# A change to a kernel

A Trainium2 kernel in raw Bass. Each change is traced through the code before it is run; then its result is given, and at the end why.

## The inputs

From the reference program:

~~~python
kernel_name = 'mk_xattn_ffn_d2_seqx_r8_a9e6c0'
~~~

The reference program's inputs, by name, type and shape:

~~~text
x: float32 [32, 128, 128]
ctx_1024: float32 [32, 120, 128]
mask_BxS2_bk0: bool [32, 120]
mask_1x1xSxS2_ik0: int32 [1, 1, 128, 120]
L0_xattn_ln_x_w: float32 [128]
L0_xattn_ln_x_b: float32 [128]
L0_xattn_ln_l_w: float32 [128]
L0_xattn_ln_l_b: float32 [128]
L0_xattn_Wq: float32 [128, 512]
L0_xattn_Wkv: float32 [128, 1024]
L0_xattn_q_scale: float32 [64]
L0_xattn_k_scale: float32 [64]
L0_xattn_Wo: float32 [512, 128]
L0_xattn_ln_o_w: float32 [128]
L0_xattn_ln_o_b: float32 [128]
L0_ffn_Wm: float32 [1536, 128]
L0_ffn_Wp: float32 [128, 1536]
L0_ffn_Wc1: float32 [32, 128]
L0_ffn_Wc2: float32 [1536, 32]
L1_xattn_w_q: float32 [128, 128]
L1_xattn_w_k: float32 [128, 128]
L1_xattn_w_v: float32 [128, 128]
L1_xattn_w_o: float32 [128, 128]
L1_ffn_g1: float32 [128]
L1_ffn_Wq: float32 [128, 128]
L1_ffn_Wdkv: float32 [128, 64]
L1_ffn_Wuk: float32 [64, 128]
L1_ffn_Wuv: float32 [64, 128]
L1_ffn_Wo: float32 [128, 128]
L1_ffn_g2: float32 [128]
L1_ffn_gate_w: float32 [128, 8]
L1_ffn_w1: float32 [8, 128, 256]
L1_ffn_w2: float32 [8, 256, 128]
~~~

## The kernel

This version passes the check below. Parts that the changes do not touch are left out, as marked.

~~~python
from contextlib import ExitStack, contextmanager
import concourse.bass as bass
from concourse import mybir
ALU = mybir.AluOpType
ACT = mybir.ActivationFunctionType
AX = mybir.AxisListType
F32 = mybir.dt.float32
BF16 = mybir.dt.bfloat16
I32 = mybir.dt.int32
U32 = mybir.dt.uint32
U8 = mybir.dt.uint8
P = 128
B = 32
D = 128
C = 120
# ... lines 16 to 25 left out
def wait(eng, sem, value):
    if isinstance(value, int) and value <= 0:
        return
    eng.wait_ge(sem, value)
# ... lines 30 to 32 left out
    def sem(name):
        given.append(nc.alloc_semaphore(f"{phase}_{name}"))
        return given[-1]
# ... lines 36 to 38 left out
def mega_kernel(nc, x_in, ctx_in, ctxT_in, keep_in, qk_mask_in, cols_in, lnow_in, lnob_in, wq0_in, wkv0_in, wo0_in,
# ... lines 40 to 42 left out
    with ctx:
        def sb(name, shape, dt=F32, stack=ctx):
            return stack.enter_context(nc.sbuf_tensor(name, shape, dt))
        X = sb("X", [P, B, D])
# ... lines 47 to 54 left out
        ident = sb("ident", [P, P])
# ... lines 56 to 71 left out
        psum = ctx.enter_context(nc.psum_tensor("psum", [P, 8, 512], F32))
        l0_attention(nc, psum, X, stats6, mean, rstd, mhalf, small, ident, ident_bf, ones, cols,
                     later_weights, x_in, cols_in, ctx_in, keep_in, lnow_in, lnob_in, wq0_in, wkv0_in, wo0_in)
        pooledT = sb("pooledT", [D, B])
        router = dict(same_entry=sb("same_entry", [P, P]), earlier=sb("earlier", [P, P]), history=sb("history", [P, Q4]),
# ... lines 77 to 83 stand in the diff
        moments_of = (stats6, mean, rstd, mhalf, small)
        l0_ffn(nc, "ffn", psum, X, X2, X3, *moments_of, ident, ones, ffn_weights, router, shared, True)
        attention16(nc, "l1", True, psum, X2, X2, *moments_of, ident, ident_bf, cols, l1_weights, mla_weights, shared, ctxT_in, None,
                    router, search)
        moe_weights = dict(w1=sb("w1", [D, 8, 256]), w2=sb("w2", [P, 16, D]), gate=sb("gate", [D, 8]))
        attention16(nc, "mla", False, psum, X2, X3, *moments_of, ident, ident_bf, cols, mla_weights, None, shared, None,
                    [(moe_weights["w1"], w1_in), (moe_weights["w2"], w2_in.rearrange("(c p) d -> p c d", p=P)),
                     (moe_weights["gate"], gate_in)], None, None)
        moe(nc, "moe", psum, X2, X3, stats6, mean, rms, mhalf, small, ident, ones, cols, moe_weights, out, router, search)
        flag = nc.values_load(router["done"][0:1, 0:1], min_val=0, max_val=1)
# ... lines 94 to 112 left out
def there(n):
    return not isinstance(n, int) or 0 <= n < B
def l0_attention(nc, psum, X, stats6, mean, rstd, mhalf, small, ident, ident_bf, ones, cols,
                 later_weights, x_in, cols_in, ctx_in, keep_in, lnow_in, lnob_in, wq_in, wkv_in, wo_in):
    H, HD = 8, 64
    K = C + P
    INNER = H * HD
    LNX_W, LNX_B, LNL_W, LNL_B, QS, KS = (cols[:, i:i + 1] for i in range(6))
    with ExitStack() as sems, ExitStack() as st:
        def sb(name, shape, dt=F32):
            return st.enter_context(nc.sbuf_tensor(name, shape, dt))
        sem = sems.enter_context(signals(nc, "l0"))
# ... lines 125 to 140 left out
        QT = [sb(f"QT{i}", [P, 4, P]) for i in range(2)]
# ... lines 142 to 147 left out
        zeroed = sem("zeroed")
# ... lines 149 to 158 left out
        with nc.Block() as block:
            @block.sync
            def _(sp):
                x_view = x_in.rearrange("b t d -> t b d")
                c_view = ctx_in.rearrange("b t d -> t b d")
                for g in range(NG):
                    sp.dma_start(X[:, g * GB:(g + 1) * GB, :], x_view[:, g * GB:(g + 1) * GB, :]).then_inc(x_loaded[g], 16)
# ... lines 166 to 170 left out
                sp.dma_start(lnow[:, :], lnow_in.broadcast_to([P, D])).then_inc(weights_loaded, 16)
                sp.dma_start(lnob[:, :], lnob_in.broadcast_to([P, D])).then_inc(weights_loaded, 16)
# ... lines 173 to 251 left out
        sum_repeated, r_turned, r_copied, pv_done, out_scaled = (
            by_unit(n) for n in ("sum_repeated", "r_turned", "r_copied", "pv_done", "out_scaled"))
        n_max = [sb(f"l_n_max{u}", [P, 4]) for u in range(2)]
        sums = [sb(f"l_sums{u}", [P, 4]) for u in range(2)]
        r_sums = [sb(f"l_r_sums{u}", [P, 4]) for u in range(2)]
        probs = [sb(f"l_probs{u}", [P, 4, K]) for u in range(2)]
        probsT = [sb(f"l_probsT{u}", [P, 2, 4, P]) for u in range(2)]
        r_wide = [sb(f"r_wide{u}", [P, 4, HD]) for u in range(2)]
        r_spread = sb("r_spread", [P, 2, P])
        outT = sb("outT", [P, 4, P])
# ... lines 262 to 270 left out
        with nc.Block() as block:
# ... lines 272 to 387 left out
                def body(n, par):
                    values_x(n + 1)
                    scores(n, 1, par)
                    project(n - 1)
                    turn_inputs(n + 2)
                    turn_probs0(n, 0)
                    turn_probs1(n, 0)
                    project_kc(n + 2)
                    turn_sums(n, 0)
                    project_q(n + 2)
                    multiply_v(n, 0, par)
                    turn_probs0(n, 1)
                    turn_kc(n + 1)
                    project_kl(n + 2)
                    turn_probs1(n, 1)
                    turn_kl(n + 1)
                    turn_q(n + 1)
                    multiply_v(n, 1, par)
                    turn_sums(n, 1)
                    values_c(n + 2)
                    scores(n + 1, 0, 1 - par)
# ... lines 409 to 476 left out
                def body(n, par):
                    copy_values_c(n + 1, 1 - par)
                    exponentials(n, 0)
                    take_projection(n - 1)
                    make_kvT(n + 2)
                    copy_pt0(n, 0)
                    copy_values_x(n + 1, 1 - par)
                    exponentials(n, 1)
                    copy_sums(n, 0)
                    copy_part(n + 2, 1, "kc_proj", "kc_copied", 6, C)
                    copy_part(n + 2, 0, "q_proj", "q_copied", 7, P)
                    copy_pt0(n, 1)
                    copy_kcT(n + 1, 1 - par)
                    copy_part(n + 2, 2, "kl_proj", "kl_copied", 7, P)
                    square_qk(n + 2)
                    copy_qT(n + 1, 1 - par)
                    copy_sums(n, 1)
                run_steps(act, body)
            @block.vector
            def _(dve):
# ... lines 497 to 530 left out
                def invert_sums(n, u):
                    if there(n):
                        wait(dve, exp_done[u], n + 1)
                        wait(dve, sum_repeated[u], n)
                        dve.reciprocal(r_sums[u][:, :], sums[u][:, :]).then_inc(sum_inverted[u], 1)
                        wait(dve, sum_inverted[u], n + 1)
                        wait(dve, r_turned[u], n)
                        dve.tensor_copy(r_wide[u][:, :, :].rearrange("p (j r) w -> p j r w", r=2),
                                        r_sums[u][:, :].rearrange("p (r j) -> p j r", r=2).unsqueeze(3).broadcast_to([P, 2, 2, HD])
                                        ).then_inc(sum_repeated[u], 1)
# ... lines 541 to 572 left out
                def body(n, par):
                    norm_inputs(n + 2)
                    maximum(n, 1)
                    invert_sums(n, 0)
                    y_moments(n - 1)
                    copy_pt1(n, 0)
                    scale_out(n, 0)
                    invert_sums(n, 1)
                    copy_pt1(n, 1)
                    copy_kl(n + 1, 1 - par)
                    copy_qT(n + 1, 1 - par)
                    sum_squares(n + 2)
                    y_normalize(n - 1)
                    maximum(n + 1, 0)
                    scale_out(n, 1)
                    x_moments(n - 2)
                run_steps(dve, body)
            @block.gpsimd
            def _(pool):
                def invert_norms(m):
                    if there(m):
                        wait(pool, s["ss_ready"], m + 1)
                        wait(pool, s["normed"], m)
                        pool.tensor_tensor(r_norm[:, :], ssm[:, :], mhalf[:, 0:3 * H], ALU.pow).then_inc(s["norm_inverted"], 1)
                def norm_qk(m):
                    if there(m):
# ... lines 599 to 601 left out
                        pool.tensor_tensor(qkn[:, :, :].rearrange("p a (h d) -> p (a h) d", d=HD),
                                           qk[:, :, :].rearrange("p a (h d) -> p (a h) d", d=HD),
                                           r_norm[:, :].unsqueeze(2).broadcast_to([P, 3 * H, HD]), ALU.mult).then_inc(s["normed"], 1)
# ... lines 605 to 618 left out
                def add_to_x(n):
                    if there(n):
# ... lines 621 to 623 left out
                        pool.tensor_tensor(row(X, n), row(X, n), y_wb[:, :], ALU.add).then_inc(s["x_added"], 1)
# ... lines 625 to 629 left out
                def body(n, par):
                    weigh(n - 2)
                    copy_keep(n + 2, par)
                    invert_deviation(n - 1)
                    add_to_x(n - 2)
                    invert_norms(n + 2)
                    norm_qk(n + 2)
                    later_scales(n)
# ... lines 638 to 643 left out
def l0_ffn(nc, phase, psum, X, X2, XN, stats6, mean, rstd, mhalf, small, ident, ones, weights, router, shared, first_only):
    with ExitStack() as sems, ExitStack() as st:
        def sb(name, shape, dt=F32):
            return st.enter_context(nc.sbuf_tensor(f"{phase}_{name}", shape, dt))
# ... lines 648 to 653 left out
        with signals(nc, phase) as sem:
            var_ready, router_consts = sem("var_ready"), sem("router_consts")
            powed, moments_step, x_stats = sem("powed"), sem("moments_step"), sem("x_stats")
            with nc.Block() as block:
                @block.vector
                def _(dve):
                    if not first_only:
                        for b in range(B):
                            dve.bn_stats(stats6[:, b, :], X[:, b, :]).then_inc(x_stats, 1)
# ... lines 663 to 678 left out
        ffn_step(nc, phase, psum, bufs, X, X, X2, XN, stats6, mean, (rstd, small, mhalf), wm, wp, None, pooledT, ident, None, 1,
                 constants, router, shared)
        if not first_only:
            route(nc, phase, psum, pooledT, wc1, wc2, same_entry, earlier, history, maskT, done, ident, ones, None, 1)
            for step in (2, 3):
                ffn_step(nc, phase, psum, bufs, XN, X, X2, XN, stats6, None, None, wm, wp, maskT, pooledT, ident, done, step)
                if step == 2:
# ... lines 686 to 702 stand in the diff
    pool.affine_select(out=own_rows[:, :], in_=own_rows[:, :], compare_op=ALU.is_ge, fill=0.0, base=0,
                       pattern=[[-8, 16]], channel_multiplier=1).then_inc(selected, 1)
    n = 2
    pool.wait_ge(selected, n)
    pool.affine_select(out=own_rows[:, :], in_=own_rows[:, :], compare_op=ALU.is_ge, fill=0.0, base=7,
# ... lines 708 to 724 left out
    for i in range(2):
        pool.tensor_tensor(pairs[:, i, :], own_rows[:, 8 * i:8 * i + 4], own_rows[:, 8 * i + 4:8 * i + 8], ALU.add).then_inc(selected, 1)
    pool.wait_ge(selected, n + 2)
    pool.tensor_tensor(own_slots[:, :], pairs[:, 0, :], pairs[:, 1, :], ALU.add).then_inc(selected, 1)
    n += 3
    for bias in (shared["l1_bias"], shared["mla_bias"]):
        for b in range(1, 4):
            for c in range(4):
                r = (c + b) % 4
                pool.wait_ge(selected, n)
                pool.tensor_copy(bias[32 * r:32 * r + 32, b, :], bias[32 * c:32 * c + 32, 0, :]).then_inc(selected, 1)
# ... lines 736 to 757 left out
def ffn_step(nc, phase, psum, bufs, SRC, X, X2, XN, stats6, mean, scales, wm, wp, maskT, pooledT, ident, done, step,
# ... lines 759 to 762 left out
    with ExitStack() as sems, ExitStack() as st:
        sem = sems.enter_context(signals(nc, f"{phase}_step{step}"))
# ... lines 765 to 769 left out
        multiplied = [sem(f"multiplied{f}") for f in range(chunks)]
# ... lines 771 to 778 left out
        zeroed, selected = sem("zeroed"), sem("selected")
# ... lines 780 to 807 left out
            def body(g, first=False, final=False):
                wait(pe, in_copied, g + 1)
                up(g, 0)
                up(g, 1)
                if not first:
                    turn_back(g - 1)
                for f in range(chunks):
                    if f + 2 < chunks:
                        up(g, f + 2)
                    if f == chunks - 2 and not final:
                        turn_in(g + 1)
                    down(g, f)
# ... lines 820 to 832 left out
            def body(g, final=False):
                if maskT is None:
                    for f in range(0, chunks, 2):
                        wait(act, hidden[f], g + 1)
                        before, back = last_in_ring(f, 4)
                        wait(act, multiplied[before], g + 1 - back)
                        act.activation(hT[f % 4][:, :], psum[:, f % ring, :], ACT.Relu).then_inc(activated[f], 1)
                if not final:
                    copy_in(g + 1)
                wait(act, multiplied[chunks - 1], g + 1)
                wait(act, out_turned, g)
                wait(act, out_summed, g)
                act.copy(yT[:, :], psum[:, 4, :]).then_inc(out_copied, 1)
# ... lines 846 to 900 left out
            def body(g, first=False, final=False):
                for k, f in enumerate(range(1, chunks, 2) if maskT is None else range(chunks)):
                    activate(g, f)
                    if k == 0 and not final:
                        load_in(g + 1)
                if not first:
                    write_out(g - 1)
                pool_out(g)
# ... lines 909 to 920 left out
def route(nc, phase, psum, pooledT, wc1, wc2, same_entry, earlier, history, maskT, done, ident, ones, flag, step):
    with ExitStack() as sems, ExitStack() as st:
        def sb(name, shape, dt=F32):
            return st.enter_context(nc.sbuf_tensor(f"{phase}_{name}_{step}", shape, dt))
        sem = sems.enter_context(signals(nc, f"{phase}_route{step}"))
# ... lines 926 to 953 left out
        totalled = sem("totalled")
# ... lines 955 to 962 left out
        def _(pe):
            with where_not_done(pe, flag):
                pe.matmul(psum[0:32, 0, 0:B], wc1[:, :], pooledT[:, :], start=True, stop=True).then_inc(z_done, 1)
                pe.wait_ge(z_taken, 1)
                for q in range(4):
                    mm = pe.matmul(psum[32 * q:32 * q + 32, 1, 0:Q4], zr[:, :], wc2[:, q * Q4:(q + 1) * Q4], start=True, stop=True)
# ... lines 969 to 991 left out
        def _(dve):
# ... lines 993 to 997 left out
            with where_not_done(dve, flag):
# ... lines 999 to 1001 left out
                dve.tensor_scalar(hit[:, :], logits[:, :], 0.0, None, ALU.is_ge, ALU.add, accum_out=count[:, 0:1]).then_inc(counted, 1)
# ... lines 1003 to 1005 left out
                dve.wait_ge(totalled, 1)
# ... lines 1007 to 1012 left out
                def count_trials(base, trials, round_):
# ... lines 1014 to 1016 left out
                    for d in range(trials):
                        c = dve.tensor_scalar(hits[d][:, :], u[:, :], trial[:, d:d + 1].bitcast(F32), None, ALU.is_ge, ALU.add,
                                              accum_out=count[:, d:d + 1])
                    c.then_inc(counted, 1)
                    dve.wait_ge(totalled, round_ + 2)
                    dve.tensor_scalar(enough[:, 0:trials], psum[:, 2, 0:trials], wanted[:, :], None, ALU.is_ge, ALU.add,
                                      accum_out=digit[:, :]).then_inc(dve_step, 1)
# ... lines 1024 to 1041 left out
                dve.tensor_scalar(hit[:, :], logits[:, :], threshold[:, :], None, ALU.is_gt, ALU.add,
                                  accum_out=count[:, 0:1]).then_inc(counted, 1)
                dve.wait_ge(totalled, DIGITS + 3)
# ... lines 1045 to 1053 left out
                dve.tensor_scalar(combined[:, :], hit[:, :], 1.0, None, ALU.mult, ALU.add, accum_out=count[:, 0:1]).then_inc(mask_ready, 1)
# ... lines 1055 to 1062 left out
    return dict(zr=sb("zr", [32, B]), logits=sb("logits", [P, Q4]), u=sb("u", [P, Q4]), bits=sb("bits", [P, Q4], I32),
                key=sb("key", [P, Q4]), low=sb("low", [P, Q4]), low_here=sb("low_here", [P, Q4]), above=sb("above", [P, Q4]),
                tried=sb("tried", [P, 3, Q4], BF16), count=sb("count", [P, 3]), totals=sb("totals", [P, 12]), digit4=sb("digit4", [P, 1]),
                offsets=sb("offsets", [P, 3]), bias=sb("trial_bias", [P, 3]), below=sb("below", [P, 1]), below4=sb("below4", [P, 1]), four=sb("four", [P, 1]), per_unit=sb("per_unit", [P, 1]),
                positive=sb("positive", [P, 1]), sign=sb("sign", [P, 1]), wanted=sb("wanted", [P, 1]), high=sb("high", [P, 1]),
                ints=sb("ints", [P, 4], I32), low_found=sb("low_found", [P, 1]), threshold=sb("threshold", [P, 1]),
# ... lines 1069 to 1089 left out
def attention16(nc, kind, l1, psum, XI, XO, stats6, mean, rstd, mhalf, small, ident, ident_bf, cols,
                weights, joined_from, shared, ctxT_in, moe_weights, router, search):
    H, HD = 16, 8
    K = C if l1 else P
    G1 = cols[:, 6:7]
    steps = run_round_steps if router else lambda eng, body: run_steps(eng, lambda n, par: body(n, par, None))
    with ExitStack() as sems, ExitStack() as st:
        def sb(name, shape, dt=F32):
# ... lines 1098 to 1104 stand in the diff
        var_ready = sem("var_ready")
        w_turned, w_copied, w_joined = sem("w_turned"), sem("w_copied"), sem("w_joined")
        z_done, z_taken, logits_done, counted_first, totalled_first, search_step = (
            sem(n) for n in ("z_done", "z_taken", "logits_done", "counted_first", "totalled_first", "search_step"))
        with nc.Block() as block:
            if joined_from:
                @block.tensor
                def _(pe):
                    pe.matmul(psum[0:32, 0, 0:B], router["wc1"][:, :], router["pooledT"][:, :], start=True, stop=True).then_inc(z_done, 1)
                    pe.transpose(psum[0:LAT, 6, 0:D], joined_from["wdkv"][:, :], ident[:, :]).then_inc(w_turned, 1)
                    pe.wait_ge(z_taken, 1)
                    for q in range(4):
                        mm = pe.matmul(psum[32 * q:32 * q + 32, 1, 0:Q4], search["zr"][:, :], router["wc2"][:, q * Q4:(q + 1) * Q4],
                                       start=True, stop=True)
                    mm.then_inc(logits_done, 1)
                    pe.wait_ge(w_copied, 1)
                    pe.matmul(psum[:, 7, 0:D], shared["wdkvT"][:, :], joined_from["wk"][:, :], start=True, stop=True)
                    pe.matmul(psum[:, 7, D:2 * D], shared["wdkvT"][:, :], joined_from["wv"][:, :], start=True, stop=True).then_inc(w_joined, 1)
                    pe.wait_ge(counted_first, 1)
                    pe.matmul(psum[:, 2, 0:1], router["same_entry"][:, :], search["count"][:, 0:1], start=True, stop=True).then_inc(totalled_first, 1)
                @block.scalar
                def _(act):
# ... lines 1127 to 1129 left out
                    act.copy(shared["wdkvT"][:, :], psum[0:LAT, 6, 0:D]).then_inc(w_copied, 1)
# ... lines 1131 to 1133 left out
            def _(dve):
# ... lines 1135 to 1139 left out
                if router:
# ... lines 1141 to 1148 left out
                    dve.tensor_scalar(t["hit"][:, :], t["logits"][:, :], 0.0, None, ALU.is_ge, ALU.add,
                                      accum_out=t["count"][:, 0:1]).then_inc(counted_first, 1)
# ... lines 1151 to 1177 left out
        qT = sb("qT", [P, P])
        kT = [sb(f"kT{i}", [P, K]) for i in range(2)]
        QX = [sb(f"QX{i}", [P, 4, P]) for i in range(2)]
# ... lines 1181 to 1187 stand in the diff
        z_turned = sem("z_turned")
        z_copied = sem("z_copied")
        x_out_made = sem("x_out_made")
# ... lines 1191 to 1199 left out
        b_shifted = sem("b_shifted")
        a_exp_done = sem("a_exp_done")
        b_exp_done = sem("b_exp_done")
# ... lines 1203 to 1210 stand in the diff
        c_loaded = [sem(f"c_loaded{i}") for i in range(2)]
        moe_weights_loaded = sem("moe_weights_loaded")
        tried = sem("tried")
        totalled = sem("totalled")
# ... lines 1215 to 1222 left out
        def round_there(k):
            return router and (not isinstance(k, int) or 0 <= k < 2 * ROUNDS)
# ... lines 1225 to 1232 left out
        def copy_group(copy, eng, n, g):
            if there(n):
                wait(eng, turned[g], n + 1)
                wait(eng, multiplied[g], n)
                copy(probsT[0:K, g, :, :], psum[0:K, 4 + g % 2, :].rearrange("k (j q) -> k j q", j=4)).then_inc(copied[g], 1)
        def copy_values(copy, eng, m, par):
            if there(m):
                wait(eng, k_copied, m + 1)
                wait(eng, multiplied[3], m - 1)
                placed = V[par][0:K, :].rearrange("k (s c) -> k s c", s=4)[:, :, 0:P].rearrange("k s (t w) -> k s t w", w=32)
                copy(placed[:, :, :, 0:HD],
                     psum[0:K, 7, 3 * P:4 * P].rearrange("k (s t d) -> k s t d", s=4, d=HD)).then_inc(v_copied, 1)
        with nc.Block() as block:
            @block.tensor
            def _(pe):
                def turn_input(m):
                    if there(m):
# ... lines 1250 to 1253 left out
                        pe.transpose(psum[:, 7, 0:P], zn[:, :], ident[:, :]).then_inc(z_turned, 1)
# ... lines 1255 to 1264 left out
                def scores(n, par):
                    if there(n):
# ... lines 1267 to 1269 left out
                        wait(pe, a_exp_done, n)
# ... lines 1271 to 1277 left out
                        for s in range(4):
                            for t in range(4):
                                mm = pe.matmul(psum[:, t, s * K:(s + 1) * K], QX[par][32 * t:32 * t + 32, s, :],
                                               kT[par][32 * t:32 * t + 32, :], start=False, stop=(s == 3),
                                               skip_group_check=True)
                        mm.then_inc(scored, 1)
                def turn_group(n, par, g):
                    if there(n):
                        wait(pe, a_exp_done if g < 2 else b_exp_done, n + 1)
                        wait(pe, copied[(g + 2) % 4], n if g < 2 else n + 1)
                        for j in range(4):
                            tr = pe.transpose(psum[0:K, 4 + g % 2, j * P:(j + 1) * P], probs[par][:, 4 * g + j, :], ident[:, :])
                        tr.then_inc(turned[g], 1)
                def multiply_v(n, par, g):
                    if there(n):
                        wait(pe, copied[g], n + 1)
                        if g == 0:
# ... lines 1295 to 1306 stand in the diff
                        pe.matmul(psum[:, 6, 2 * P:3 * P], outT[:, :], wo[:, :], start=True, stop=True).then_inc(projected, 1)
                def total_trials(k):
                    if round_there(k):
                        wait(pe, tried, k + 1)
                        pe.matmul(psum[:, 6, 3 * P:3 * P + 12], router["same_entry"][:, :],
                                  search["count"][:, :].unsqueeze(2).broadcast_to([P, 3, 4]), start=True, stop=True).then_inc(totalled, 1)
                def body(n, par, k):
                    turn_group(n - 1, 1 - par, 3)
                    turn_input(n + 1)
                    project(n - 2)
                    turn_group(n - 1, 1 - par, 2)
                    project_qkv(n + 1, 1 - par)
                    multiply_v(n - 1, 1 - par, 0)
                    multiply_v(n - 1, 1 - par, 1)
                    turn_group(n, par, 1)
                    multiply_v(n - 1, 1 - par, 2)
# ... lines 1323 to 1328 stand in the diff
            @block.scalar
            def _(act):
                def copy_q(m):
                    if there(m):
                        wait(act, qkv_proj, m + 1)
                        wait(act, q_spread, m)
                        act.mul(qT[:, :], psum[:, 7, P:2 * P], float(HD) ** -0.5).then_inc(q_copied, 1)
                def copy_k(m, par):
                    if there(m):
                        wait(act, qkv_proj, m + 1)
                        wait(act, scored, m - 1)
                        act.copy(kT[par][:, :], psum[:, 7, 2 * P:2 * P + K]).then_inc(k_copied, 1)
                def exp_a(n, par):
# ... lines 1342 to 1350 stand in the diff
                        wait(act, b_shifted, n + 1)
                        act.activation(probs[par][:, 8:16, :], probs[par][:, 8:16, :], ACT.Exp).then_inc(b_exp_done, 1)
                def try_number(k, d):
                    if round_there(k):
# ... lines 1355 to 1358 left out
                        c = act.activation(search["tried"][:, d, :], search["key"][:, :], ACT.Sign, bias=search["bias"][:, d:d + 1],
                                           scale=search["per_unit"][:, :], accum_out=search["count"][:, d:d + 1])
                        if d == 2:
                            c.then_inc(tried, 1)
                def body(n, par, k):
                    copy_q(n + 1)
                    copy_group(act.copy, act, n - 1, 2)
                    copy_k(n + 1, 1 - par)
                    if router and par == 0:
                        try_number(k - 1, 2)
                    exp_b(n, par)
                    if router and par == 1:
                        try_number(k, 0)
                        try_number(k, 1)
                    copy_group(act.copy, act, n, 0)
                    exp_a(n + 1, 1 - par)
                steps(act, body)
            @block.vector
            def _(dve):
                def max_a(n, par):
                    if there(n):
                        wait(dve, scored, n + 1)
                        dve.tensor_reduce(n_max[par][:, 0:8].rearrange("p (c j) -> p c j", c=2),
                                          psum[:, 0:2, 0:4 * K].rearrange("p c (j k) -> p c j k", k=K), AX.X, ALU.max,
                                          negate=True).then_inc(max_a_taken, 1)
                def max_b(n, par):
                    if there(n):
                        wait(dve, scored, n + 1)
                        dve.tensor_reduce(n_max[par][:, 8:16].rearrange("p (c j) -> p c j", c=2),
                                          psum[:, 2:4, 0:4 * K].rearrange("p c (j k) -> p c j k", k=K), AX.X, ALU.max,
                                          negate=True).then_inc(max_b_taken, 1)
                def shift_b(n, par):
                    if there(n):
# ... lines 1392 to 1411 stand in the diff
                        if not l1:
                            wait(dve, x_out_made, n + 1)
                        dve.tensor_tensor(row(XO, n), psum[:, 6, 2 * P:3 * P], row(XO, n), ALU.add).then_inc(projection_added, 1)
                def take_stats(n):
                    if there(n):
                        wait(dve, projection_added, n + 1)
                        dve.bn_stats(row(stats6, n), row(XO, n)).then_inc(x_stats, 1)
                def read_digit(k):
                    if round_there(k):
                        wait(dve, totalled, k + 1)
                        wait(dve, below_made, k)
                        dve.tensor_scalar(search["totals"][:, :], psum[:, 6, 3 * P:3 * P + 12], search["wanted"][:, :], None, ALU.is_ge,
                                          ALU.add, accum_out=search["digit4"][:, :]).then_inc(digit_read, 1)
                def second_half():
                    t = search
# ... lines 1427 to 1433 left out
                    dve.tensor_tensor(t["key"][:, :], t["low_here"][:, :], t["above"][:, :], ALU.add)
                    first_trials(dve, t).then_inc(halved, 1)
                def body(n, par, k):
                    copy_input(dve, n + 1)
# ... lines 1438 to 1450 stand in the diff
                    max_a(n + 1, 1 - par)
                    if router and par == 0 and isinstance(k, int) and k == ROUNDS:
                        second_half()
                steps(dve, body)
                dve.wait_ge(x_stats, B)
            @block.gpsimd
            def _(pool):
                def centre(m):
                    if there(m):
                        wait(pool, z_made, m)
                        if not l1:
                            wait(pool, x_out_made, m)
                        pool.tensor_tensor(centred[:, :], row(XI, m), mean[:, entries(m)].broadcast_to([P, D]),
                                           ALU.subtract).then_inc(x_centred, 1)
                def norm_input(m):
                    if there(m):
                        wait(pool, x_centred, m + 1)
                        wait(pool, z_turned, m)
                        pool.tensor_tensor(zn[:, :], centred[:, :], (rstd if l1 else scale)[:, entries(m)].broadcast_to([P, D]),
                                           ALU.mult).then_inc(z_made, 1)
                def norm_output(m):
                    if there(m) and not l1:
                        wait(pool, x_centred, m + 1)
                        pool.tensor_tensor(row(XO, m), centred[:, :], rstd[:, entries(m)].broadcast_to([P, D]),
                                           ALU.mult).then_inc(x_out_made, 1)
                def spread_q(m, par):
                    if there(m):
                        wait(pool, q_copied, m + 1)
                        wait(pool, scored, m - 1)
                        pool.tensor_tensor(QX[par][:, :, :], qT[:, :].unsqueeze(1).broadcast_to([P, 4, P]),
                                           own_slots[:, :].unsqueeze(2).broadcast_to([P, 4, P]), ALU.mult).then_inc(q_spread, 1)
                def next_trials(k):
                    if round_there(k):
# ... lines 1484 to 1490 left out
                        pool.tensor_tensor(t["bias"][:, :], t["offsets"][:, :], t["below"][:, :].broadcast_to([P, 3]), ALU.add).then_inc(bias_made, 1)
# ... lines 1492 to 1495 left out
                def later_scales(n):
                    if isinstance(n, int) and n < 2:
                        some = slice(FIRST + 7 * (n + 2), FIRST + 7 * (n + 3))
# ... lines 1499 to 1511 stand in the diff
                steps(pool, body)
            if moe_weights:
# ... lines 1514 to 1529 left out
def moe(nc, phase, psum, X2, X3, stats6, mean, rms, mhalf, small, ident, ones, cols, weights, out, router, search):
    NE, HID, HALVES = 8, 256, 2
    G2 = cols[:, 7:8]
    N = GB * P
    with ExitStack() as sems, ExitStack() as st:
        def sb(name, shape, dt=F32):
            return st.enter_context(nc.sbuf_tensor(f"{phase}_{name}", shape, dt))
        sem = sems.enter_context(signals(nc, phase))
# ... lines 1538 to 1569 left out
        RING = 4
# ... lines 1571 to 1588 left out
        with nc.Block() as block:
            @block.tensor
            def _(pe):
# ... lines 1592 to 1597 left out
                def ask_gate(g, par):
                    wait(pe, s["h_copied"], g + 1)
                    wait(pe, s["logits_copied"], g)
                    for b in range(GB):
                        mm = pe.matmul(psum[:, 1, b * NE:(b + 1) * NE], hT[par][:, b * P:(b + 1) * P], gate[:, :],
                                       start=True, stop=True)
                    mm.then_inc(s["gated"], 1)
# ... lines 1605 to 1610 left out
                def down(g, e):
# ... lines 1612 to 1614 left out
                    for b in range(GB):
                        for half in range(HALVES):
                            i = 2 * e + half
                            mm = pe.matmul(psum[:, 5 + e % 2, b * D:(b + 1) * D], hid[i % RING][:, b * P:(b + 1) * P], w2[:, i, :],
# ... lines 1619 to 1628 left out
                def body(g, par, final=False):
                    for i in range(NC_):
                        up(g, par, i)
                        if i % 2 == 1 and i >= 3:
                            down(g, (i - 3) // 2)
                        if router and isinstance(g, int) and g == 0 and i == 9:
                            total_ends()
                        if router and final and i == 1:
                            total_gain()
                        if i == 7 and not final:
                            turn_input(g + 1)
                        if i == 9 and not final:
                            ask_gate(g + 1, 1 - par)
                    down(g, NE - 1)
# ... lines 1643 to 1659 left out
                def body(g, par, final=False):
                    for i in range(NC_):
                        wait(act, hidden[i], g + 1)
                        if i >= RING:
                            wait(act, expert[(i - RING) // 2], g + 1)
                        else:
                            wait(act, expert[(NC_ - RING + i) // 2], g)
                        act.activation(hid[i % RING][:, :], psum[:, 2 + i % BANKS, :], ACT.Silu).then_inc(activated[i], 1)
                        if i == 7 and not final:
                            copy_h(g + 1, 1 - par)
                        if i == 13 and not final:
                            squash(g + 1)
# ... lines 1672 to 1679 left out
            def _(dve):
# ... lines 1681 to 1728 left out
                def count_ends():
                    t = search
                    dve.tensor_scalar(t["equal"][:, :], t["logits"][:, :], t["threshold"][:, :], None, ALU.is_equal, ALU.add,
                                      accum_out=t["final_count"][:, 1:2])
                    dve.tensor_scalar(t["hit"][:, :], t["logits"][:, :], t["threshold"][:, :], None, ALU.is_gt, ALU.add,
                                      accum_out=t["final_count"][:, 0:1]).then_inc(ends_counted, 1)
# ... lines 1735 to 1795 left out
                def body(g, par, final=False):
                    a = acc[par]
                    xs = entries(g * GB, GB)
                    wait(pool, stored[par], 8 * GB * (g - par))
                    pool.tensor_tensor(a[:, :, :], X2[:, xs, :], X3[:, xs, :], ALU.add).then_inc(s["x_summed"], 1)
                    wait(pool, s["x_summed"], g + 1)
                    for e in range(NE):
                        wait(pool, weighted[e], g + 1)
                        if e:
                            wait(pool, summed[e - 1], g + 1)
                        pool.tensor_tensor(a[:, :, :], a[:, :, :], prod[e % 2][:, :, :], ALU.add).then_inc(summed[e], 1)
# ... lines 1807 to 1859 left out
~~~

## The check

Each version is built for the chip and then run in the instruction-level simulator with its race detector on. The run must end, and the outputs must be finite and agree with the reference within bounds. A version can fail by a data race, a semaphore race, a deadlock, NaN or inf, wrong values, a read of memory that it has not written, or a refusal by the build. The simulator fills memory that was never written with NaN and refuses most reads of bytes that still belong to an earlier tile. The race detector takes semaphore waits and drains, with what follows from them, as order. Queue order serves between TensorE's matmuls and transposes, except in the row-tile case below; on another engine it does not order a compute instruction's write after an earlier compute instruction's read, whatever the distance. It also counts as data races, when nothing orders them, two engines on one PSUM bank and 32-partition quadrant, reads included; two matmuls from different row tiles of one tiling mode into one bank and quadrant; and two Pool instructions in which different Q7 cores both read or both write the same 16 partitions, the cores being counted from each operand's start partition. A wait on an engine's compute instruction covers its earlier compute instructions. Most reads of SBUF or PSUM bytes last written under another tensor's name are refused, padding included.

## Change 1, to the kernel above

~~~diff
--- before.py
+++ after.py
@@ -77,7 +77,7 @@
                       maskT=sb("maskT", [P, 3, P]), done=sb("done", [P, 1], I32), wc1=ffn_weights["wc1"], wc2=ffn_weights["wc2"],
                       pooledT=pooledT)
         search = search_tiles(sb)
-        shared = dict(V=[sb(f"V{i}", [P, 4 * (P + 8)]) for i in range(2)], ONE=sb("ONE", [P, 4 * (32 + 8)]),
+        shared = dict(V=[sb(f"V{i}", [P, 4 * (P + 8)]) for i in range(2)],
                       own_rows=sb("own_rows", [P, 16]), row_pairs=sb("row_pairs", [P, 2, 4]), own_slots=sb("own_slots", [P, 4]),
                       l1_bias=sb("l1_bias", [P, 4, C], BF16), mla_bias=sb("mla_bias", [P, 4, P], BF16), l1_mask=l1_weights["mask"],
                       wdkvT=sb("wdkvT", [LAT, D]), joined=sb("joined", [D, 2, D]))
@@ -686,17 +686,14 @@
                     route(nc, phase, psum, pooledT, wc1, wc2, same_entry, earlier, history, maskT, done, ident, ones, done, step)
 def make_constants(pool, router, shared, zeroed, selected):
     same_entry, earlier = router["same_entry"], router["earlier"]
-    own_rows, pairs, own_slots, ONE, bias = (shared[k] for k in ("own_rows", "row_pairs", "own_slots", "ONE", "mla_bias"))
+    own_rows, pairs, own_slots, bias = (shared[k] for k in ("own_rows", "row_pairs", "own_slots", "mla_bias"))
     pool.memset(same_entry[:, :], 0.0).then_inc(zeroed, 1)
     pool.memset(earlier[:, :], 0.0).then_inc(zeroed, 1)
     pool.memset(own_rows[:, :], 1.0).then_inc(zeroed, 1)
     pool.memset(bias[:, 0, :], 0.0).then_inc(zeroed, 1)
-    pool.memset(ONE[:, :], 0.0).then_inc(zeroed, 1)
     for q in range(2):
         pool.memset(shared["V"][q][:, :], 0.0)
-    pool.wait_ge(zeroed, 5)
-    for slot in range(4):
-        pool.memset(ONE[:, slot * 40:slot * 40 + 8], 1.0)
+    pool.wait_ge(zeroed, 4)
     n = 0
     pool.affine_select(out=bias[:, 0, :], in_=bias[:, 0, :], compare_op=ALU.is_ge, fill=-1e9, base=0,
                        pattern=[[-1, P]], channel_multiplier=1).then_inc(selected, 1)
@@ -1098,7 +1095,7 @@
             return st.enter_context(nc.sbuf_tensor(f"{kind}_{name}", shape, dt))
         sem = sems.enter_context(signals(nc, kind))
         wq, wk, wv, wo = (weights[k] for k in ("wq", "wk", "wv", "wo"))
-        V, ONE, own_slots, joined = (shared[k] for k in ("V", "ONE", "own_slots", "joined"))
+        V, own_slots, joined = (shared[k] for k in ("V", "own_slots", "joined"))
         bias = shared["l1_bias" if l1 else "mla_bias"]
         scale = sb("scale", [P, B])
         step = sem("moments_step")
@@ -1181,7 +1178,9 @@
         n_max = [sb(f"n_max{i}", [P, H]) for i in range(2)]
         probs = [sb(f"probs{i}", [P, H, K]) for i in range(2)]
         probsT = sb("probsT", [P, 4, 4, P])
-        r_sums = sb("r_sums", [P, P])
+        sums = [sb(f"sums{i}", [P, H]) for i in range(2)]
+        r_sums = sb("r_sums", [P, H])
+        r_spread = sb("r_spread", [P, P])
         outT = sb("outT", [P, P])
         x_centred = sem("x_centred")
         z_made = sem("z_made")
@@ -1203,8 +1202,11 @@
         turned = [sem(f"turned{g}") for g in range(4)]
         copied = [sem(f"copied{g}") for g in range(4)]
         multiplied = [sem(f"multiplied{g}") for g in range(4)]
+        b_summed = sem("b_summed")
         sums_inverted = sem("sums_inverted")
         out_scaled = sem("out_scaled")
+        inverses_turned = sem("inverses_turned")
+        inverses_copied = sem("inverses_copied")
         projected = sem("projected")
         projection_added = sem("projection_added")
         x_stats = sem("x_stats")
@@ -1295,12 +1297,15 @@
                             wait(pe, v_copied, n + 1)
                             wait(pe, projection_added, n)
                         for tile in range(4):
-                            pe.matmul(psum[32 * tile:32 * tile + 32, 6, 0:P], V[par][0:K, g * P + 32 * tile:g * P + 32 * tile + 32],
+                            mm = pe.matmul(psum[32 * tile:32 * tile + 32, 6, 0:P], V[par][0:K, g * P + 32 * tile:g * P + 32 * tile + 32],
                                       probsT[0:K, g, tile, :], start=(g == 0), stop=(g == 3), skip_group_check=True)
-                        for tile in range(4):
-                            mm = pe.matmul(psum[32 * tile:32 * tile + 32, 6, P:2 * P], ONE[0:K, 32 * g:32 * g + 32],
-                                           probsT[0:K, g, tile, :], start=False, stop=(g == 3), skip_group_check=True)
                         mm.then_inc(multiplied[g], 1)
+                def turn_inverses(n):
+                    if there(n):
+                        wait(pe, sums_inverted, n + 1)
+                        pe.transpose(psum[:, 6, P:2 * P],
+                                     r_sums[:, :].rearrange("p (s t) -> p t s", t=4).unsqueeze(3).broadcast_to([P, 4, 4, HD]),
+                                     ident[:, :]).then_inc(inverses_turned, 1)
                 def project(n):
                     if there(n):
                         wait(pe, out_scaled, n + 1)
@@ -1323,6 +1328,7 @@
                     multiply_v(n - 1, 1 - par, 3)
                     if router and par == 0:
                         total_trials(k - 1)
+                    turn_inverses(n - 1)
                     scores(n + 1, 1 - par)
                     turn_group(n, par, 0)
                 steps(pe, body)
@@ -1342,9 +1348,10 @@
                     if there(n):
                         wait(act, max_a_taken, n + 1)
                         wait(act, turned[1], n - 1)
+                        wait(act, sums_inverted, n - 1)
                         for h in range(8):
                             e = act.activation(probs[par][:, h, :], psum[:, h // 4, (h % 4) * K:(h % 4 + 1) * K], ACT.Exp,
-                                               bias=n_max[par][:, h:h + 1])
+                                               bias=n_max[par][:, h:h + 1], accum_out=sums[par][:, h:h + 1])
                         e.then_inc(a_exp_done, 1)
                 def exp_b(n, par):
                     if there(n):
@@ -1392,20 +1399,27 @@
                         wait(dve, max_b_taken, n + 1)
                         wait(dve, turned[3], n - 1)
                         wait(dve, turned[2], n - 1)
+                        wait(dve, b_summed, n - 1)
                         dve.tensor_tensor(probs[par][:, 8:16, :].rearrange("p (c j) k -> p c j k", c=2),
                                           psum[:, 2:4, 0:4 * K].rearrange("p c (j k) -> p c j k", k=K),
                                           n_max[par][:, 8:16].rearrange("p (c j) -> p c j", c=2).unsqueeze(3).broadcast_to([P, 2, 4, K]),
                                           ALU.add).then_inc(b_shifted, 1)
-                def invert_sums(n):
-                    if there(n):
-                        wait(dve, multiplied[3], n + 1)
+                def invert_sums(n, par):
+                    if there(n):
+                        wait(dve, a_exp_done, n + 1)
+                        wait(dve, b_summed, n + 1)
+                        wait(dve, inverses_turned, n)
+                        dve.reciprocal(r_sums[:, :], sums[par][:, :]).then_inc(sums_inverted, 1)
+                def copy_inverses(n):
+                    if there(n):
+                        wait(dve, inverses_turned, n + 1)
                         wait(dve, out_scaled, n)
-                        dve.reciprocal(r_sums[:, :], psum[:, 6, P:2 * P]).then_inc(sums_inverted, 1)
+                        dve.tensor_copy(r_spread[:, :], psum[:, 6, P:2 * P]).then_inc(inverses_copied, 1)
                 def scale_out(n):
                     if there(n):
-                        wait(dve, sums_inverted, n + 1)
+                        wait(dve, inverses_copied, n + 1)
                         wait(dve, projected, n)
-                        dve.tensor_tensor(outT[:, :], psum[:, 6, 0:P], r_sums[:, :], ALU.mult).then_inc(out_scaled, 1)
+                        dve.tensor_tensor(outT[:, :], psum[:, 6, 0:P], r_spread[:, :], ALU.mult).then_inc(out_scaled, 1)
                 def add_projection(n):
                     if there(n):
                         wait(dve, projected, n + 1)
@@ -1438,13 +1452,12 @@
                     copy_group(dve.tensor_copy, dve, n - 1, 3)
                     add_projection(n - 2)
                     max_b(n, par)
+                    invert_sums(n - 1, 1 - par)
                     take_stats(n - 2)
                     shift_b(n, par)
                     copy_group(dve.tensor_copy, dve, n, 1)
                     copy_values(dve.tensor_copy, dve, n + 1, 1 - par)
-                    if router and par == 0 and round_there(k - 1):
-                        wait(dve, totalled, k)
-                    invert_sums(n - 1)
+                    copy_inverses(n - 1)
                     if router and par == 0:
                         read_digit(k - 1)
                     scale_out(n - 1)
@@ -1499,13 +1512,18 @@
                         inverse_roots(pool, rstd, small[:, 0, :], mhalf, some).then_inc(scales_made, 1)
                         if not l1:
                             inverse_roots(pool, scale, small[:, 1, :], mhalf, some).then_inc(scales_made, 1)
+                def sum_b(n, par):
+                    if there(n):
+                        wait(pool, b_exp_done, n + 1)
+                        pool.tensor_reduce(sums[par][:, 8:16], probs[par][:, 8:16, :], AX.X, ALU.add).then_inc(b_summed, 1)
+                def body(n, par, k):
+                    spread_q(n + 1, 1 - par)
                     if isinstance(n, int) and n == 2:
                         pool.wait_ge(scales_made, 4 if l1 else 8)
-                def body(n, par, k):
-                    centre(n + 1)
-                    norm_output(n + 1)
-                    norm_input(n + 1)
-                    spread_q(n + 1, 1 - par)
+                    centre(n + 2)
+                    norm_input(n + 2)
+                    norm_output(n + 2)
+                    sum_b(n, par)
                     if router and par == 0:
                         next_trials(k - 1)
                     later_scales(n)
~~~

### Trace

1. The diff in order.
 - `shared` loses `ONE`; `make_constants` loses its memsets, and the `zeroed` wait goes from 5 to 4.
 - `attention16` drops `ONE`, adds `sums[2]`, makes `r_sums` [P,16], adds `r_spread` [P,128].
 - New semaphores: `b_summed`, `inverses_turned`, `inverses_copied`.
 - `multiply_v` loses the four `ONE` matmuls into bank 6, columns P:2P.
 - PE gains `turn_inverses` (transpose into bank 6, P:2P).
 - `exp_a` gains `accum_out` and a `sums_inverted` wait; `shift_b` gains a `b_summed` wait.
 - DVE: `invert_sums` moves early, `copy_inverses` is new, `scale_out` reads `r_spread`, and the extra `totalled` wait goes.
 - Pool: `sum_b` is new, `centre`/`norm_input`/`norm_output` move to n+2, and the `scales_made` wait moves.

2. Constants. Counted memsets are `same_entry`, `earlier`, `own_rows`, `bias`: four increments, matching `wait_ge(zeroed, 4)`. The V memsets never had an increment. No printed line still names `ONE`. Space: 640 bytes leave `shared`; `sums`, `r_sums` and `r_spread` take 128+64+512 against the old 512, so the total falls.

3. Is the head order the same? For group g and tile, the window `V[g*P+32*tile ...]` starts at 128g+32tile; V holds (s,t,d) at 136s+32t+d, so s=g, t=tile lands at offset 8g. Output partition is 32·tile+8g+d for head 4g+tile. The old `ONE` window 32g has ones at 40·slot, so at offset 8g: the same rows. The new operand `"p (s t) -> p t s"` broadcast over 8 puts head 4s+t at column 32t+8s+d. With g=2, tile=1 the head is 9 at rows 48 to 55 both ways. The scores put bank t, slot s at probability index 4t+s, consistent with `probs[4*g+j]`. Values agree.

4. Are all sums written before the read? Heads 0–7 come from eight ACTIVATEs with `accum_out`, the last signalling `a_exp_done`. Heads 8–15 come from `sum_b` after `b_exp_done >= n+1`. `invert_sums` waits both at n+1. All 16 columns on 128 partitions are written. The sum spans K in each row, the same K that `ONE[0:K]` covered.

5. Reuse of buffers. `exp_a(n)` overwrites `sums[par][0:8]`, last read by the inversion of n-2; `sums_inverted >= n-1` covers it. `sum_b(n)` has no such wait, which looks open. It waits `b_exp_done >= n+1`, `exp_b(n)` waits `b_shifted >= n+1`, and DVE issues `invert_sums(n-1)` before `shift_b(n)`; a wait on that instruction covers earlier ones, so n-2 is read. The columns written by ACT and Pool are disjoint. `shift_b(n)` rewrites `probs[par]` after `b_summed >= n-1`, covering `sum_b(n-2)`. `r_sums` is rewritten after `inverses_turned >= n`, and `r_spread` after `out_scaled >= n`.

6. Bank 6 collisions and bits. In PE body n the order is `project(n-2)`, `multiply_v(n-1,0..3)`, `total_trials(k-1)`, `turn_inverses(n-1)`. `multiply_v(n-1,0)` waits `projection_added >= n-1`, hence all earlier DVE reads of bank 6 (`copy_inverses(n-2)`, `read_digit`, `scale_out(n-2)`, `add_projection(n-2)`). DVE touches bank 6 again only at `copy_inverses(n-1)`, after `inverses_turned >= n`.
 By the Trainium skill, matmuls complete in program order, so that wait also covers `total_trials`; this replaces the removed `totalled` wait. `read_digit` and `scale_out` follow, and the next PE access, `project(n-1)`, waits `out_scaled >= n`. The accumulation group has ended at g=3 before any transpose clears `has_written`; data remains, as the Trainium skill says only bits are cleared. `turn_inverses` rewrites only columns P:2P.

7. Pool look-ahead. Does n+2 miss entry 0? `later_scales` slices `FIRST + 7*(n+2)` for n below 2, so bodies start at n=-2: `centre(0)` runs there. Four chunks of 7 plus FIRST=4 make 32, so norms 0–3 are available in bodies -2 to 1. Body 2 waits `scales_made` 4 or 8 ahead of `norm_input(4)`; bodies -2..1 have given exactly 4 or 8.
 `centred` is rewritten by `centre(m)` after `z_made >= m` and, for mla, `x_out_made >= m`, so moving `norm_output` last leaves no open read. `zn` is rewritten after `z_turned >= m`. Does the earlier `z_made` lose an order that `turn_input` inherited? Formerly `z_made` of m followed `spread_q(m-1)` from the previous body; now it follows `spread_q(m-1)` in the same body. The order is kept. `add_projection` for mla still waits `x_out_made >= n+1`.

8. Deadlock, first trips. Body -2: Pool makes z for entry 0; `sum_b(-2)` is absent. Body -1: PE turns 0; Pool's `spread_q(0)` waits `q_copied >= 1`, fed by PE `project_qkv(0)`; then `norm_input(1)` waits `z_turned >= 1`, already made; scores(0) follow. Body 0: `shift_b(0)`, `exp_b(0)`, `sum_b(0)`; before this Pool waits `q_copied >= 2` and `z_turned >= 2`, from `turn_input(1)`, fed by `z_made` 2 of body -1.
 Body 1: DVE inverts entry 0 after `b_summed >= 1`; PE turns it; DVE copies it.

9. Middle trip n=10 and end. `invert_sums(9)` needs `b_summed >= 10` from Pool body 9, which needs `shift_b(9)` in DVE body 9. `turn_inverses(9)` precedes `scores(11)`; its input was inverted before DVE's `shift_b(10)`, with no need of `scores(11)`. `exp_a(11)` needs `sums_inverted >= 10`, the same inversion. DVE's `copy_group(10,1)` and `copy_values(11)` need PE's `turn_group(10,1)` and `qkv_proj`, both ahead of `turn_inverses(9)`. Pool's `next_trials` follows `sum_b(10)`, and no printed producer of `b_exp_done >= 11` needs it in that trip. At n=32, `invert_sums(31)`, its turn and copy still run; `project(31)` and `add_projection(31)` follow at 33. No cycle appears; the step drivers are left out.

10. Operand legality. `sum_b` is fp32 on Pool in SBUF, reducing the free axis; each core stays on its 16 partitions. The transpose input is four-dimensional with a zero step, 128 columns in all, partitions in dim 0; the Trainium skill gives an operand a 4-D layout and takes partitions from dim 0 alone. Whether the builder's `transpose` accepts this shape is not stated. `total_trials` uses a three-dimensional broadcast, which is weaker evidence. Output is fp32 into one bank.

11. The orders and counts close, and the head mapping matches. The riskiest access is `sum_b` rewriting `sums[par][:, 8:16]` without its own release, closed by `wait(pool, b_exp_done, n + 1)` through `shift_b`. The remaining doubt is the builder's view of the broadcast transpose and Pool reduction. The forecast is a pass.

Verdict before the run: it passes the check (chance of passing: 77 in 100).

### Result

The version was refused by the build.

~~~text
AssertionError: matmul: the stationary operand (lhsT) lowers to [[16, 128], [1, 4], [4, 4], [0, 8]], which must be a [K, M] pattern with exactly one free dimension (got 4 dims including the partition dim); slice or rearrange lhsT so its free dims merge (the compiler back end: "RHS AP can only have one free dimension")
  line 1334, in _: steps(pe, body)
  line 1076, in run_round_steps: body(n, n % 2, n // 2)
  line 1331, in body: turn_inverses(n - 1)
  line 1306, in turn_inverses: pe.transpose(psum[:, 6, P:2 * P],
~~~

## Trying a fix

Step 10 left it open whether `transpose` takes the broadcast. The message settles that: `[16, 128]` is the partition dimension of `r_sums` [P, H], and `[1, 4], [4, 4], [0, 8]` are t, s and the repetition over HD, three free dimensions where the stationary operand may have one. The steps 1, 4 and 0 cannot merge. The input of `transpose` becomes lhsT, so the line in `turn_inverses` set the fault off. The broadcast in `total_trials` is the moving operand. The 128 columns have to form one free dimension in SBUF before the transpose. `reciprocal` can write them in t, s, d order from a broadcast view of `sums[par]`, under the existing waits and without another semaphore. `r_sums` then needs [P, P].

~~~diff
--- before.py
+++ after.py
@@ -1180,5 +1180,5 @@
         probsT = sb("probsT", [P, 4, 4, P])
         sums = [sb(f"sums{i}", [P, H]) for i in range(2)]
-        r_sums = sb("r_sums", [P, H])
+        r_sums = sb("r_sums", [P, P])
         r_spread = sb("r_spread", [P, P])
         outT = sb("outT", [P, P])
@@ -1304,7 +1304,5 @@
                     if there(n):
                         wait(pe, sums_inverted, n + 1)
-                        pe.transpose(psum[:, 6, P:2 * P],
-                                     r_sums[:, :].rearrange("p (s t) -> p t s", t=4).unsqueeze(3).broadcast_to([P, 4, 4, HD]),
-                                     ident[:, :]).then_inc(inverses_turned, 1)
+                        pe.transpose(psum[:, 6, P:2 * P], r_sums[:, :], ident[:, :]).then_inc(inverses_turned, 1)
                 def project(n):
                     if there(n):
@@ -1410,5 +1408,7 @@
                         wait(dve, b_summed, n + 1)
                         wait(dve, inverses_turned, n)
-                        dve.reciprocal(r_sums[:, :], sums[par][:, :]).then_inc(sums_inverted, 1)
+                        dve.reciprocal(r_sums[:, :].rearrange("p (t s d) -> p t s d", s=4, d=HD),
+                                       sums[par][:, :].rearrange("p (s t) -> p t s", t=4).unsqueeze(3).broadcast_to([P, 4, 4, HD])
+                                       ).then_inc(sums_inverted, 1)
                 def copy_inverses(n):
                     if there(n):
~~~

The stationary operand is now one contiguous run of 128 columns, and head 4s+t still lands at 32t+8s+d. All waits and counts stay. `sums`, `r_sums` and `r_spread` take 128+512+512 bytes, the same 1152 as the old `ONE` and `r_sums`. The risks are that `reciprocal` refuses the four-dimensional broadcast, although `tensor_copy` and `tensor_tensor` take such views, and that a fault behind the refusal appears, such as in the Pool reduction. A pass is likely. Chance of passing: 80 in 100.

The patched version was refused by the build.

~~~text
AssertionError: assertion failed: (engine == EngineType::DVE &&
matches!(axis, AxisListType::X | AxisListType::XY | AxisListType::XYZ |
AxisListType::XYZW)) ||
(engine == EngineType::Pool &&
matches!(axis, AxisListType::C | AxisListType::XYZWC))
  line 1530, in _: steps(pool, body)
  line 1076, in run_round_steps: body(n, n % 2, n // 2)
  line 1526, in body: sum_b(n, par)
  line 1518, in sum_b: pool.tensor_reduce(sums[par][:, 8:16], probs[par][:, 8:16, :], AX.X, ALU.add).then_inc(b_summed, 1)
~~~

### A second try, on top of the first

The stationary-operand fault is gone: the build now passes the patched lines of `turn_inverses` and `invert_sums`, and a second fault that it hid shows. The assertion lets `tensor_reduce` run on DVE over X to XYZW, or on Pool over C or XYZWC only. `sum_b` asks Pool for `AX.X`. Change 1 added that call, and step 11 named the Pool reduction as a doubt. Heads 8 to 15 still need their K columns added along the row, and DVE may do that. `sum_b(n - 1, 1 - par)` can stand just before `invert_sums(n - 1, 1 - par)`, with its wait on `b_exp_done`. `shift_b` keeps its `b_summed` wait. Since the writer of `sums[par][:, 8:16]` now shares a queue with its reader, a wait on `sums_inverted` must order the write after the inversion two entries earlier.

~~~diff
--- before.py
+++ after.py
@@ -1403,4 +1403,9 @@
                                           n_max[par][:, 8:16].rearrange("p (c j) -> p c j", c=2).unsqueeze(3).broadcast_to([P, 2, 4, K]),
                                           ALU.add).then_inc(b_shifted, 1)
+                def sum_b(n, par):
+                    if there(n):
+                        wait(dve, b_exp_done, n + 1)
+                        wait(dve, sums_inverted, n - 1)
+                        dve.tensor_reduce(sums[par][:, 8:16], probs[par][:, 8:16, :], AX.X, ALU.add).then_inc(b_summed, 1)
                 def invert_sums(n, par):
                     if there(n):
@@ -1453,4 +1458,5 @@
                     add_projection(n - 2)
                     max_b(n, par)
+                    sum_b(n - 1, 1 - par)
                     invert_sums(n - 1, 1 - par)
                     take_stats(n - 2)
@@ -1513,8 +1519,4 @@
                         if not l1:
                             inverse_roots(pool, scale, small[:, 1, :], mhalf, some).then_inc(scales_made, 1)
-                def sum_b(n, par):
-                    if there(n):
-                        wait(pool, b_exp_done, n + 1)
-                        pool.tensor_reduce(sums[par][:, 8:16], probs[par][:, 8:16, :], AX.X, ALU.add).then_inc(b_summed, 1)
                 def body(n, par, k):
                     spread_q(n + 1, 1 - par)
@@ -1524,5 +1526,4 @@
                     norm_input(n + 2)
                     norm_output(n + 2)
-                    sum_b(n, par)
                     if router and par == 0:
                         next_trials(k - 1)
~~~

DVE already reduces over X in `max_a` and `max_b`. In body n, `copy_group(n - 1, 3)` comes first and needs `turned[3]` at n, hence `b_exp_done` at n, so the moved wait closes no cycle. `b_summed` is still raised once per entry before `invert_sums(n - 1)` and `shift_b(n)`. No space is added. What remains is a fault only the run can show, such as an order lost through Pool's look-ahead and hidden in left-out lines. Chance of passing: 84 in 100.

The patched version passed the check.

The run confirms that the build takes both repairs and that the check passes; the patched version was not run on a chip. The patch cures both faults. It gives up row sums on Pool beside DVE. If it were split into one ACTIVATE per head, `exp_b` could sum with `accum_out`, as `exp_a` does; that was not run. The second cause's "must order" is false: in the preceding body `invert_sums` already waited `inverses_turned`, raised after that inversion, so the added wait is redundant.

## Why change 1 failed

A transpose is lowered to a matmul with its data as the stationary operand, and the builder gives that operand exactly one free dimension. A moving operand and a DVE operand may have several, so the spreading belongs before the transpose.

The second fault is a rule on engine and axis: a reduction along the free dimension is accepted by the build on DVE, while Pool may reduce only over the partition axis or all axes together.

Before the change, the `ONE` matmuls summed and spread in one step. Their operands were plain slices, and no row sum of the probabilities was asked of Pool.

On a chip. The build refuses this version, so no program exists and nothing reaches a chip.

The trace in hindsight. Step 10 went wrong. It called the transpose input "four-dimensional with a zero step", then leaned on the general 4-D operand layout and noted `total_trials` as weaker evidence. That broadcast, `search["count"][:, :].unsqueeze(2).broadcast_to([P, 3, 4])`, is the moving operand of `pe.matmul`, so it was no evidence for the stationary place.

The printed code pointed at the difference: the stationary operands in view are plain slices such as `V[par][0:K, ...]` and `router["same_entry"][:, :]`, and the other printed transposes take plain slices such as `zn[:, :]` and `probs[par][:, 4 * g + j, :]`. `l0_attention` builds `r_wide` with `dve.tensor_copy` from a similar broadcast, although the line that turns it is left out.

Step 10 also passed `pool.tensor_reduce` because each core stays on its 16 partitions. That speaks to a race between cores, not to whether the build takes the axis, and the second run refused it. The printed reductions over `AX.X` in `max_a` and `max_b` are on DVE. Step 11 named both doubts, yet ranked the rewrite of `sums[par][:, 8:16]` as the riskiest access.

To carry over. When a change feeds a rearranged or broadcast view to a TensorE transpose or as lhsT, write out its [step, count] list and check that the free dimensions merge into one; a multi-dimensional moving operand elsewhere does not show that the stationary one may be so. When it puts a reduction on an engine, check that this engine may reduce over that axis.
